# Startup reordered: small loads and exp first, LoRA loads on two semaphores, the first four tile splits interleaved with evacuation of the delta product on the Scalar engine

A Trainium2 kernel in raw Bass, reviewed for correctness before it was run.

## The reference

~~~python
import numpy as np
import jax
import jax.numpy as jnp
def _softmax(x, axis=-1):
    return jax.nn.softmax(x, axis=axis)
def _gelu(x):
    return jax.nn.gelu(x, approximate=True)
def _silu(x):
    return jax.nn.silu(x)
def _sigmoid(x):
    return jax.nn.sigmoid(x)
def _layernorm(x, axis=-1, eps=1e-05):
    m = jnp.mean(x, axis=axis, keepdims=True)
    v = jnp.var(x, axis=axis, keepdims=True)
    return (x - m) / jnp.sqrt(v + eps)
def _scatter_add(tgt, idx, src, axis=0):
    return tgt.at[idx].add(src)
def _segment_sum(src, seg, n):
    return jax.ops.segment_sum(src, seg, n)
kernel_name = 'mk_cond_resid_d4_seqx_r4_27de65'
def setup_inputs(seed: int=0):
    np.random.seed(seed)
    _w = jnp.asarray
    def _rec_inputs():
        import jax
        import jax.numpy as jnp
        _rk = jax.random.key(seed)
        x = -0.000125 + 0.9999 * jax.random.normal(jax.random.fold_in(_rk, 1), (8, 256, 1024), jnp.float32)
        _lenS = 256 - jax.random.randint(jax.random.fold_in(_rk, 7), (8,), 0, max(1, 256 // 4) + 1, jnp.int32)
        _lenS2 = 256 - jax.random.randint(jax.random.fold_in(_rk, 8), (8,), 0, max(1, 256 // 4) + 1, jnp.int32)
        condB_codebook = -0.0625 + 0.715345 * jax.random.normal(jax.random.fold_in(_rk, 11), (8,), jnp.float32)
        itok_B_0_7 = jax.random.randint(jax.random.fold_in(_rk, 12), (8,), 0, 8, jnp.int32)
        itok_B_0_23 = jax.random.randint(jax.random.fold_in(_rk, 13), (8,), 0, 24, jnp.int32)
        itok_B_0_15 = jax.random.randint(jax.random.fold_in(_rk, 14), (8,), 0, 16, jnp.int32)
        return (x, condB_codebook, itok_B_0_7, itok_B_0_23, itok_B_0_15)
    x, condB_codebook, itok_B_0_7, itok_B_0_23, itok_B_0_15 = _rec_inputs()
    def _L0_cond_setup():
        import jax, jax.numpy as jnp
        import numpy as np
        GROUP = 128
        LORA_ALPHA = 32.0
        LORA_RANK = 64
        key = jax.random.key(seed)
        k1, k2, k3, k4 = jax.random.split(key, 4)
        O, I = (1024, 1024)
        x = jax.random.normal(k1, (4, 512, I), dtype=jnp.float32)
        weight = jax.random.normal(k2, (O, I), dtype=jnp.float32) * 0.02
        wg = weight.reshape(O, I // GROUP, GROUP)
        scale_log = jnp.log(jnp.clip(jnp.max(jnp.abs(wg), axis=2, keepdims=True), 1e-05))
        codebook = jnp.array([-1.0, -0.25, 0.0, 1.0], dtype=jnp.float32)
        lora_A = jax.random.normal(k3, (LORA_RANK, I), dtype=jnp.float32) * 0.02
        lora_B = jax.random.normal(k4, (O, LORA_RANK), dtype=jnp.float32) * 0.02
        return {'x': x, 'weight': weight, 'scale_log': scale_log, 'codebook': codebook, 'lora_A': lora_A, 'lora_B': lora_B}
    _L0_cond_all = _L0_cond_setup()
    _L0_cond_in = {k: v for k, v in _L0_cond_all.items() if k in ('weight', 'scale_log', 'lora_A', 'lora_B')}
    del _L0_cond_all
    def _L1_cond_setup():
        import jax, jax.numpy as jnp
        import numpy as np
        TOP_K = 2
        LANG_BIAS = 5.0
        SCALING = 32.0 / 16.0
        LANGUAGE_PAD_ID = -1
        key = jax.random.key(seed)
        ks = jax.random.split(key, 6)
        B, T, D, O, E, R = (4, 512, 1024, 1024, 8, 16)
        x = jax.random.normal(ks[0], (B, T, D), dtype=jnp.float32)
        language_ids = jax.random.randint(ks[1], (B,), 0, E).astype(jnp.int64)
        W = jax.random.normal(ks[2], (O, D), dtype=jnp.float32) * (1.0 / np.sqrt(D))
        Wr = jax.random.normal(ks[3], (E, D), dtype=jnp.float32) * (1.0 / np.sqrt(D))
        A = jax.random.normal(ks[4], (E, R, D), dtype=jnp.float32) * (1.0 / np.sqrt(D))
        Bm = jax.random.normal(ks[5], (O, R), dtype=jnp.float32) * 0.0
        Bm = jnp.broadcast_to(Bm, (E, O, R)) + jax.random.normal(ks[5], (E, O, R), dtype=jnp.float32) * 0.02
        return {'x': x, 'language_ids': language_ids, 'W': W, 'Wr': Wr, 'A': A, 'B': Bm}
    _L1_cond_all = _L1_cond_setup()
    _L1_cond_in = {k: v for k, v in _L1_cond_all.items() if k in ('W', 'Wr', 'A', 'B')}
    del _L1_cond_all
    def _L2_cond_setup():
        import jax, jax.numpy as jnp
        import numpy as np
        R = 16
        ALPHA = 32
        SCALING = ALPHA / R
        SLOTS = 32
        IN_F = 1024
        OUT_F = 1024
        B, T = (8, 256)
        key = jax.random.key(seed)
        k1, k2, k3, k4, k5, k6 = jax.random.split(key, 6)
        x = jax.random.normal(k1, (B, T, IN_F), dtype=jnp.float32)
        adapter_mapping = jax.random.randint(k2, (B,), 0, SLOTS, dtype=jnp.int32)
        W = jax.random.normal(k3, (OUT_F, IN_F), dtype=jnp.float32) * 0.02
        b = jax.random.normal(k4, (OUT_F,), dtype=jnp.float32) * 0.02
        lora_As = jax.random.normal(k5, (SLOTS, IN_F, R), dtype=jnp.float32) * 0.02
        lora_Bs = jax.random.normal(k6, (SLOTS, R, OUT_F), dtype=jnp.float32) * 0.02
        return {'x': x, 'adapter_mapping': adapter_mapping, 'W': W, 'b': b, 'lora_As': lora_As, 'lora_Bs': lora_Bs}
    _L2_cond_all = _L2_cond_setup()
    _L2_cond_in = {k: v for k, v in _L2_cond_all.items() if k in ('W', 'b', 'lora_As', 'lora_Bs')}
    del _L2_cond_all
    def _L3_cond_setup():
        import jax, jax.numpy as jnp
        import numpy as np
        MAX_LORAS = 16
        IN, OUT = (1024, 1024)
        B, S = (8, 512)
        key = jax.random.key(seed)
        k1, k2, k3 = jax.random.split(key, 3)
        x = jax.random.normal(k1, (B, S, IN), dtype=jnp.float32)
        adapter_ids = jax.random.randint(k2, (B,), 0, MAX_LORAS)
        weight = jax.random.normal(k3, (MAX_LORAS, OUT, IN), dtype=jnp.float32) * 0.02
        return {'x': x, 'adapter_ids': adapter_ids, 'weight': weight}
    _L3_cond_all = _L3_cond_setup()
    _L3_cond_in = {k: v for k, v in _L3_cond_all.items() if k in ('weight',)}
    del _L3_cond_all
    return {'x': x, 'condB_codebook': condB_codebook, 'itok_B_0_7': itok_B_0_7, 'itok_B_0_23': itok_B_0_23, 'itok_B_0_15': itok_B_0_15, 'L0_cond_weight': _L0_cond_in['weight'], 'L0_cond_scale_log': _L0_cond_in['scale_log'], 'L0_cond_lora_A': _L0_cond_in['lora_A'], 'L0_cond_lora_B': _L0_cond_in['lora_B'], 'L1_cond_W': _L1_cond_in['W'], 'L1_cond_Wr': _L1_cond_in['Wr'], 'L1_cond_A': _L1_cond_in['A'], 'L1_cond_B': _L1_cond_in['B'], 'L2_cond_W': _L2_cond_in['W'], 'L2_cond_b': _L2_cond_in['b'], 'L2_cond_lora_As': _L2_cond_in['lora_As'], 'L2_cond_lora_Bs': _L2_cond_in['lora_Bs'], 'L3_cond_weight': _L3_cond_in['weight']}
def reference(x, condB_codebook, itok_B_0_7, itok_B_0_23, itok_B_0_15, L0_cond_weight, L0_cond_scale_log, L0_cond_lora_A, L0_cond_lora_B, L1_cond_W, L1_cond_Wr, L1_cond_A, L1_cond_B, L2_cond_W, L2_cond_b, L2_cond_lora_As, L2_cond_lora_Bs, L3_cond_weight):
    import jax
    import jax.numpy as jnp
    def _L0_cond_ref(x, weight, scale_log, codebook, lora_A, lora_B):
        import jax, jax.numpy as jnp
        import numpy as np
        GROUP = 128
        LORA_ALPHA = 32.0
        LORA_RANK = 64
        O, I = weight.shape
        lora_delta = lora_B @ lora_A * (LORA_ALPHA / LORA_RANK)
        cb = codebook / jnp.clip(jnp.max(jnp.abs(codebook)), 1e-08)
        scale = jnp.exp(scale_log)
        wg = (weight + lora_delta).reshape(O, I // GROUP, GROUP)
        normalized = wg / scale
        thresholds = (cb[:-1] + cb[1:]) * 0.5
        idx = jnp.searchsorted(thresholds, normalized, side='left')
        quantized = cb[idx]
        w = jax.lax.stop_gradient(quantized - normalized) + normalized
        w_q = (w * scale).reshape(O, I)
        w_eff = w_q + lora_delta
        return x @ w_eff.T
    def _L1_cond_ref(x, language_ids, W, Wr, A, B):
        import jax, jax.numpy as jnp
        import numpy as np
        TOP_K = 2
        LANG_BIAS = 5.0
        SCALING = 32.0 / 16.0
        LANGUAGE_PAD_ID = -1
        base = jnp.einsum('btd,od->bto', x, W)
        E = Wr.shape[0]
        logits = jnp.einsum('btd,ed->bte', x.astype(jnp.float32), Wr.astype(jnp.float32))
        expert_targets = language_ids
        valid = expert_targets >= 0
        tgt = jnp.where(valid, expert_targets, 0)
        bias = jax.nn.one_hot(tgt, E, dtype=logits.dtype) * LANG_BIAS
        bias = jnp.where(valid[:, None], bias, 0.0)
        logits = logits + bias[:, None, :]
        topw, topi = jax.lax.top_k(logits, TOP_K)
        weights = jax.nn.softmax(topw, axis=-1)
        gates = jnp.sum(jax.nn.one_hot(topi, E, dtype=weights.dtype) * weights[..., None], axis=-2)
        gates = gates.astype(x.dtype)
        h = jnp.einsum('btd,erd->bter', x, A)
        lora_out = jnp.einsum('bter,bte,eor->bto', h, gates, B)
        return base + SCALING * lora_out
    def _L2_cond_ref(x, adapter_mapping, W, b, lora_As, lora_Bs):
        import jax, jax.numpy as jnp
        import numpy as np
        R = 16
        ALPHA = 32
        SCALING = ALPHA / R
        SLOTS = 32
        IN_F = 1024
        OUT_F = 1024
        B, T = (8, 256)
        base_out = jnp.einsum('bti,oi->bto', x, W) + b
        A = lora_As[adapter_mapping]
        Bm = lora_Bs[adapter_mapping]
        lora_h = jnp.einsum('bti,bir->btr', x, A)
        lora_out = jnp.einsum('btr,bro->bto', lora_h, Bm)
        return base_out + lora_out * SCALING
    def _L3_cond_ref(x, adapter_ids, weight):
        import jax, jax.numpy as jnp
        import numpy as np
        MAX_LORAS = 16
        IN, OUT = (1024, 1024)
        B, S = (8, 512)
        w = weight[adapter_ids]
        return jnp.einsum('bsi,boi->bso', x, w)
    x = x + _L0_cond_ref(x, L0_cond_weight, L0_cond_scale_log, condB_codebook, L0_cond_lora_A, L0_cond_lora_B)
    x = x + _L1_cond_ref(x, itok_B_0_7, L1_cond_W, L1_cond_Wr, L1_cond_A, L1_cond_B)
    x = x + _L2_cond_ref(x, itok_B_0_23, L2_cond_W, L2_cond_b, L2_cond_lora_As, L2_cond_lora_Bs)
    x = x + _L3_cond_ref(x, itok_B_0_15, L3_cond_weight)
    return x
_drawn_inputs = setup_inputs
def setup_inputs(seed=0):
    import zlib
    import numpy as np
    out = dict(_drawn_inputs(seed))
    spreads = {}
    factors = {'L1_cond_Wr': 3.97, 'L2_cond_b': 7.196}
    for name, (base, spread) in spreads.items():
        noise = np.random.default_rng([zlib.crc32(name.encode()), seed]).standard_normal(out[name].shape)
        drawn = base * np.exp(spread * noise) if base else spread * noise
        out[name] = jnp.asarray(drawn.astype(out[name].dtype))
    for name, factor in factors.items():
        out[name] = (out[name] * factor).astype(out[name].dtype)
    return out
~~~

## The kernel before

This version passed the check below.

Parts that the change does not touch are left out, as marked.

~~~python
from contextlib import ExitStack
import concourse.bass as bass
from concourse import mybir
F32 = mybir.dt.float32
F32R = mybir.dt.float32r
I32 = mybir.dt.int32
ALU = mybir.AluOpType
ACT = mybir.ActivationFunctionType
AX_X = mybir.AxisListType.X
P = 128
D = 1024
KT = D // P
NB = 8
TB = 256
TG = 512
G = NB * TB // TG
NE = 8
R1 = 16
ER = NE * R1
R0 = 64
R2 = 16
NL = 8
U0 = D
UE = U0 + NB * R2
A0 = UE + R2
UO = A0 + ER + NE
EW = UO + R2
TW = ER + NE + R2
S1W = (UE - 0) // 3
S2W = 436
assert 3 * S1W == UE and 3 * S2W >= UO and 3 * S2W <= EW and S1W + P <= 512
RAW = 4
AHEAD = 2
TILES = [("bcat", 0)]
# ... lines 35 to 38 left out
LEVELS = NL - 1
BEATS = KT * LEVELS
def phase1_plan():
    plan, beat = [], 0
    def beats(n):
        nonlocal beat
        out = [("beat", b) for b in range(beat, min(beat + n, BEATS + LEVELS + 1))]
        beat += len(out)
        return out
    for n, (kind, t) in enumerate(TILES):
        if kind == "w1" and t % KT == 1 and t > KT:
            plan += [("evac", t // KT - 1)]
        plan += [("split", n)]
        if kind == "w1":
            plan += beats(1 if t < KT else 2)
# ... lines 54 to 58 left out
def build(nc, x, cb, lang, id2, id3, w0, scale_log, lora_a, lora_bt, w1, wrt, at, bcat,
          w2t, b, las, lbs, w3t, y):
    plan = phase1_plan()
    with ExitStack() as ctx:
        def sb(name, shape, dt):
            return ctx.enter_context(nc.sbuf_tensor(name, shape, dt))
        def sem(name):
            return ctx.enter_context(nc.semaphore(name))
        e_hi = sb("e_hi", [P, KT, EW], F32R)
        e_lo = sb("e_lo", [P, KT, EW], F32R)
        with ExitStack() as early:
            w0_n = early.enter_context(nc.sbuf_tensor("w0_n", [P, KT, D], F32))
            w0_delta = early.enter_context(nc.sbuf_tensor("w0_delta", [P, KT, D], F32))
# ... lines 72 to 74 left out
        ring_lo = sb("ring_lo", [P, 4, 512], F32R)
        raw = sb("raw", [P, RAW, D], F32)
        xraw = sb("xraw", [P, 2, D], F32)
        tmp = sb("tmp", [P, 6, 512], F32)
        bc_hi = sb("bc_hi", [P, D], F32R)
# ... lines 80 to 85 left out
        h2_tok = sb("h2_tok", [P, 4, 2 * R2], F32)
        g_tok = sb("g_tok", [P, 4, ER], F32)
        ident = sb("ident", [P, P], F32)
        wr_raw = sb("wr_raw", [P, KT, NE], F32)
        bias_col = sb("bias_col", [P, KT], F32)
        scl = sb("scl", [P, KT, NE], F32)
        rscl = sb("rscl", [P, KT, NE], F32)
        cbt = sb("cbt", [P, 6, NL], F32)
        cbs = sb("cbs", [P, 4], F32)
        thr = sb("thr", [P, NL], F32)
        dif = sb("dif", [P, NL], F32)
        iota_i = sb("iota_i", [P, NE], I32)
        iota_f = sb("iota_f", [P, NE], F32)
        lang_i = sb("lang_i", [P, NB], I32)
        lang_f = sb("lang_f", [P, NB], F32)
        lbias = sb("lbias", [P, NB, NE], F32)
        ids_sb = sb("ids_sb", [1, 2, NB], I32)
        lg = sb("lg", [P, 4, NE], F32)
        mx = sb("mx", [P, 4, 4], F32)
        gw = sb("gw", [P, 6, 4], F32)
        oh = sb("oh", [P, 3, 4, NE], F32)
        ps = ctx.enter_context(nc.psum_tensor("ps", [P, 8, 512], F32))
        x_hi = w0_hi[:, 0:4, :].rearrange("p a (c t) -> p (a c) t", t=TG)
        x_lo = w0_lo[:, 0:4, :].rearrange("p a (c t) -> p (a c) t", t=TG)
        x3_hi = w0_hi[:, 4:8, :].rearrange("p a (c t) -> p (a c) t", t=TG)
        x3_lo = w0_lo[:, 4:8, :].rearrange("p a (c t) -> p (a c) t", t=TG)
        gt_hi, gt_lo = bc_hi[:, 0:TG], bc_lo[:, 0:TG]
        bs_half = [bc_hi[0:96, TG:D], bc_lo[0:96, TG:D]]
        bs_raw = tmp[0:96, 4:6, :].rearrange("p a c -> p (a c)")
        acc = [tmp[:, 0:2, :], xraw[:, 0, :].rearrange("p (h c) -> p h c", h=2)]
        lvl = [tmp[:, 2:4, :], xraw[:, 1, :].rearrange("p (h c) -> p h c", h=2)]
        s_small = sem("s_small")
        s_ids = sem("s_ids")
        s_lora = sem("s_lora")
        lora_hi = sem("lora_hi")
        lora_lo = sem("lora_lo")
        s_w0t = [sem(f"s_w0_{t}") for t in range(KT)]
        s_raw = [sem(f"s_raw{i}") for i in range(RAW)]
        diag_done = sem("diag_done")
        hi_done = sem("hi_done")
        lo_done = sem("lo_done")
        lo_pool = sem("lo_pool")
        delta_mm = sem("delta_mm")
        delta_out = sem("delta_out")
        w1_used = sem("w1_used")
        bank_done = sem("bank_done")
        ev_hi = sem("ev_hi")
        ev_lo = sem("ev_lo")
        n_done = sem("n_done")
        q_acc = sem("q_acc")
        q_add = sem("q_add")
        q_ste = sem("q_ste")
        q_scaled = sem("q_scaled")
        q_diag = sem("q_diag")
        q_hi = sem("q_hi")
        q_lo = sem("q_lo")
        s_exp = sem("s_exp")
        s_set = sem("s_set")
        s_ident = sem("s_ident")
        s_iota = sem("s_iota")
        s_zero = sem("s_zero")
        s_x = [sem(f"s_x{i}") for i in range(2)]
        s_w3 = [sem(f"s_w3_{i}") for i in range(RAW)]
        s_bs = sem("s_bs")
        x_hi_done = sem("x_hi_done")
        x_lo_done = sem("x_lo_done")
        x_used = sem("x_used")
# ... lines 153 to 163 left out
        g_done = sem("g_done")
        gt_mm = sem("gt_mm")
        gt_hi_done = sem("gt_hi_done")
        gt_done = sem("gt_done")
        h2_mm = sem("h2_mm")
        h2_tok_done = sem("h2_tok_done")
        h2t_mm = sem("h2t_mm")
        h2_hi_done = sem("h2_hi_done")
        h2_done = sem("h2_done")
        x3_mm = sem("x3_mm")
        x3_hi_done = sem("x3_hi_done")
        x3_done = sem("x3_done")
        y_mm = sem("y_mm")
        y_free = sem("y_free")
        y_out = [sem(f"y_out{i}") for i in range(4)]
        block = ctx.enter_context(nc.Block())
        def raw_use(n):
            return n % RAW, 16 * (n // RAW + 1)
        as_n = TILES.index(("as", 0))
        def as_extra(n):
            return 16 * (NB - 1) if n >= as_n and n % RAW == as_n % RAW else 0
        def hi_count(n):
            return n + 1 + (n > TILES.index(("a", 0)))
        def diag_count(n):
            return sum(TILES[i][0] in ("w1", "w2") for i in range(n + 1))
        def by_pool(n):
            return TILES[n][0] == "w1" and TILES[n][1] >= KT and TILES[n][1] % 2 == 1
        def lo_of(n):
            return (lo_pool if by_pool(n) else lo_done), sum(by_pool(i) == by_pool(n) for i in range(n + 1))
        stack_b, stack_a, stack_al = br_hi[:, 0:D], br_lo[:, 0:D], e_lo[:, KT - 1, 0:D]
        SET_RSCL, SET_END = 1, 23
        Y_BANKS = [[3, 4, 5, 6], [0, 2, 1, 7]]
        X_CREDIT, W3_CREDIT, BS_CREDIT, Y_CREDIT = 2, 2 * RAW, 2, 16
        GATE_STEPS, GATE_DV = 21, 14
        @block.sync
        def _(sp):
            sp.dma_start(ids_sb[0:1, 0, :], id2.rearrange("(o n) -> o n", o=1)).then_inc(s_ids, 16)
            sp.dma_start(ids_sb[0:1, 1, :], id3.rearrange("(o n) -> o n", o=1)).then_inc(s_ids, 16)
            def small(dst, src):
                sp.dma_start(dst, src).then_inc(s_small, 16)
            def load_raw(n):
                kind, t = TILES[n]
                slot, _ = raw_use(n)
                if n >= RAW:
                    sp.wait_ge(*lo_of(n - RAW))
                k = t % KT
                if kind == "as":
                    for i in range(NB):
                        a = sp.value_load(ids_sb[0:1, 0, i:i + 1], min_val=0, max_val=las.shape[0] - 1)
                        sp.dma_start(raw[:, slot, i * P:(i + 1) * P],
                                     las[bass.ds(a, 1)].rearrange("a p c -> p (a c)")).then_inc(s_raw[slot], 16)
                else:
                    src = {"bcat": bcat, "a": at}.get(kind)
                    if src is None:
                        src = (w1 if kind == "w1" else w2t)[k * P:(k + 1) * P, :]
                    sp.dma_start(raw[:, slot, :], src).then_inc(s_raw[slot], 16)
            def load_w0(t):
                sp.dma_start(w0_n[:, t, :], w0[t * P:(t + 1) * P, :]).then_inc(s_w0t[t], 16)
            for half in (slice(0, R0), slice(R0, P)):
                sp.dma_start(xraw[half, 0, :], lora_bt).then_inc(s_lora, 16)
                sp.dma_start(xraw[half, 1, :], lora_a).then_inc(s_lora, 16)
            for n in range(RAW):
                load_raw(n)
            small(scl[:, :, :], scale_log)
            small(cbt[:, 0, :], cb.rearrange("(o n) -> o n", o=1).to_broadcast([P, NL]))
            small(lang_i[:, :], lang.rearrange("(o n) -> o n", o=1).to_broadcast([P, NB]))
            small(wr_raw[:, :, :], wrt)
            small(bias_col[:, :], b)
            load_w0(0)
            sp.wait_ge(s_ids, 32)
            w0_at = 1
            for n in range(RAW, len(TILES)):
                load_raw(n)
                if TILES[n][0] == "w1" and TILES[n][1] % 2 == 0 and w0_at < KT:
                    load_w0(w0_at)
                    w0_at += 1
            def load_x(g, i):
                sp.wait_ge(x_lo_done, 4 * g + i + 1)
                sp.dma_start(xraw[:, i % 2, :], x[bass.ds(g, 1), :, i * D:(i + 1) * D]
                             .rearrange("g p c -> p (g c)")).then_inc(s_x[i % 2], 16)
            def load_w3(g, j, k):
                slot = k % RAW
                a = sp.value_load(ids_sb[0:1, 1, bass.ds(2 * g + j, 1)], min_val=0,
                                  max_val=w3t.shape[0] - 1)
                sp.wait_ge(w3_lo, 2 * (16 * g + 8 * j + k + 1))
                sp.dma_start(raw[:, slot, :], w3t[bass.ds(a, 1), k * P:(k + 1) * P, :]
                             .rearrange("a p c -> p (a c)")).then_inc(s_w3[slot], 16)
            def load_bs(g):
                for j in range(2):
                    a = sp.value_load(ids_sb[0:1, 0, bass.ds(2 * g + j, 1)], min_val=0,
                                      max_val=lbs.shape[0] - 1)
                    sp.wait_ge(bs_done, 2 * (g + 1))
                    for c in range(3):
                        sp.dma_start(bs_raw[32 * c + R2 * j:32 * c + R2 * (j + 1), :],
                                     lbs[bass.ds(a, 1)].rearrange("a r c -> (a r) c")).then_inc(s_bs, 16)
            def group(g, last):
                load_bs(g)
                if not last:
                    load_x(g + 1, 0)
                    load_x(g + 1, 1)
                for k in range(KT):
                    load_w3(g, 0, k)
# ... lines 266 to 270 left out
            for i in range(4):
                load_x(0, i)
            with sp.Fori(0, G - 1) as g:
                group(g, False)
            group(G - 1, True)
        @block.gpsimd
        def _(pool):
# ... lines 278 to 294 left out
            def split_lo(n):
                t = TILES[n][1]
                sl = slice(2 * (t % 2), 2 * (t % 2) + 2)
                pool.wait_ge(hi_done, hi_count(n))
                pool.tensor_tensor(ring_lo[:, sl, :], raw[:, n % RAW, :].rearrange("p (h c) -> p h c", h=2),
                                   ring_hi[:, sl, :].bitcast(F32), ALU.subtract).then_inc(lo_pool, 1)
            def add_delta(j):
                pool.wait_ge(s_w0t[j], 16)
                pool.wait_ge(delta_out, 2 * (j + 1))
                pool.tensor_tensor(w0_n[:, j, :], w0_n[:, j, :], w0_delta[:, j, :], ALU.add).then_inc(n_done, 1)
            def make_n(j):
                if j == 0:
# ... lines 307 to 328 left out
            for kind, n in plan:
                if kind == "split":
                    if n + AHEAD < len(TILES) and TILES[n + AHEAD][0] in ("w1", "w2"):
                        add_identity(n + AHEAD)
                    if by_pool(n):
                        split_lo(n)
                if kind == "beat":
                    j, level = divmod(n, LEVELS)
                    if level == 0 and 0 < j <= KT:
                        ste(j - 1)
                    if level == 2 and j + 1 < KT:
                        add_delta(j + 1)
                    if level == 3 and j + 1 < KT:
                        make_n(j + 1)
                    if level == 5 and j > 0:
                        w0_identity(j - 1)
            def now(g):
                pool.wait_ge(h2_mm, g)
                for j, at_col in ((0, UE), (1, UO)):
                    cols = bass.ds(U0 + R2 * j + 2 * R2 * g, R2)
                    pool.tensor_copy(e_hi[:, :, at_col:at_col + R2], e_hi[:, :, cols]).then_inc(now_ready, 1)
                    pool.tensor_copy(e_lo[:, :, at_col:at_col + R2], e_lo[:, :, cols]).then_inc(now_ready, 1)
                    pool.tensor_copy(br_now_hi[:, j, :], br_hi[:, cols]).then_inc(now_ready, 1)
                    pool.tensor_copy(br_now_lo[:, j, :], br_lo[:, cols]).then_inc(now_ready, 1)
            def w3_identity(g, j, k):
                slot = k % RAW
                d = raw[:, slot, k * P:(k + 1) * P]
                pool.wait_ge(s_w3[slot], 16 * (4 * g + 2 * j + k // RAW + 1))
                pool.tensor_tensor(d, d, ident[:, :], ALU.add).then_inc(w3_diag, 1)
            def group(g, last):
                for j in range(2):
                    for k in range(KT):
                        w3_identity(g, j, k)
                        if j == 0 and k == 5 and not last:
                            now(g + 1)
            pool.wait_ge(ev_lo, 6 * KT)
            now(0)
            with pool.Fori(0, G - 1) as g:
                group(g, False)
            group(G - 1, True)
        @block.scalar
        def _(act):
            act.wait_ge(s_lora, 64)
            act.activation(stack_b, xraw[:, 0, :], ACT.Copy).then_inc(lora_hi, 1)
            act.activation(stack_a, xraw[:, 1, :], ACT.Copy).then_inc(lora_hi, 1)
            act.wait_ge(s_small, 16 * 5)
            act.activation(scl[:, :, :], scl[:, :, :], ACT.Exp).then_inc(s_exp, 1)
            for i in range(2 * KT):
                j, h = divmod(i, 2)
                act.wait_ge(delta_mm, i + 1)
                act.activation(w0_delta[:, j, h * 512:(h + 1) * 512], ps[:, i % 8, :], ACT.Copy,
                               scale=0.5).then_inc(delta_out, 1)
            def split_hi(n):
                kind, t = TILES[n]
                slot, landed = raw_use(n)
                src = raw[:, slot, :]
                act.wait_ge(s_raw[slot], landed + as_extra(n))
                if kind in ("w1", "w2"):
                    act.wait_ge(diag_done, diag_count(n))
                if kind == "w1":
                    if t >= 2:
                        q_old, k_old = divmod(t - 2, KT)
                        if k_old == KT - 1:
                            act.wait_ge(bank_done, KT * (q_old + 1))
                        else:
                            act.wait_ge(w1_used, (KT - 1) * q_old + k_old + 1)
                    dst = ring_hi[:, 2 * (t % 2):2 * (t % 2) + 2, :]
                    src = src.rearrange("p (h c) -> p h c", h=2)
                elif kind == "w2":
                    dst = e_hi[:, t, 0:D]
                elif kind == "bcat":
                    dst = bc_hi[:, :]
                elif kind == "as":
                    dst = e_hi[:, :, U0:UE].rearrange("p k (b r) -> p k b r", b=NB)
                    src = src.rearrange("p (b k r) -> p k b r", b=NB, k=KT)
                elif kind == "a":
                    dst = e_hi[:, :, A0:A0 + ER]
                    src = src.rearrange("p (k c) -> p k c", k=KT)
                act.activation(dst, src, ACT.Copy).then_inc(hi_done, 1)
                if kind == "a":
                    act.activation(e_hi[:, :, A0 + ER:UO], wr_raw[:, :, :], ACT.Copy).then_inc(hi_done, 1)
            def beat(b):
                j, level = divmod(b, LEVELS)
                if j < KT:
                    for h in range(2):
                        if level > 0:
                            act.wait_ge(q_acc, 14 * j + 2 * (level - 1) + h + 1)
                            act.activation(lvl[j % 2][:, h, :], acc[j % 2][:, h, :], ACT.Identity,
                                           bias=dif[:, LEVELS - 1 - level:LEVELS - level]).then_inc(q_add, 1)
                if level == 0 and 0 < j <= KT:
                    for h in range(2):
                        act.wait_ge(q_acc, 14 * (j - 1) + 2 * (LEVELS - 1) + h + 1)
                        act.activation(lvl[(j - 1) % 2][:, h, :], acc[(j - 1) % 2][:, h, :], ACT.Identity,
                                       bias=cbt[:, 1, 0:1]).then_inc(q_add, 1)
                if level == 6 and j > 0:
                    act.wait_ge(q_diag, j)
                    act.activation(w0_hi[:, j - 1, :].rearrange("p (h c) -> p h c", h=2),
                                   acc[(j - 1) % 2][:, :, :], ACT.Copy).then_inc(q_hi, 1)
            def evac(q):
                step, c0, w = chunk(q)
                for m in range(KT):
                    act.wait_ge(bank_done, KT * q + m + 1)
                    ins = act.activation(e_hi[:, m, c0:c0 + w], ps[:, m, 0:w], ACT.Copy)
                    if step == 0 and m < 3:
                        ins.then_inc(ev_hi, 1)
                        ins = act.activation(br_hi[:, c0 + m * P:c0 + (m + 1) * P], ps[:, m, w:w + P], ACT.Copy)
                    ins.then_inc(ev_hi, 1)
            def split_x(g, i):
                act.wait_ge(s_x[i % 2], 16 * (2 * g + i // 2 + 1))
                act.activation(x_hi[:, 2 * i:2 * i + 2, :], xraw[:, i % 2, :].rearrange("p (c t) -> p c t", c=2),
                               ACT.Copy).then_inc(x_hi_done, 1)
            act.wait_ge(s_set, SET_END)
            for kind, n in plan:
                if kind == "split":
                    split_hi(n)
                elif kind == "beat":
                    beat(n)
                elif kind == "evac":
                    evac(n)
                else:
                    act.wait_ge(w0_used, n + 1)
                    split_x(0, n)
            def split_w3(g, j, k):
                act.wait_ge(w3_diag, 16 * g + 8 * j + k + 1)
                for h in range(2):
                    old = 2 * k + h - 4
                    done = (2 * KT - 2) * (2 * g + j)
                    if old >= 0:
                        act.wait_ge(ring_free, done + (2 * KT - 2) + old + 1)
                    elif old < -2:
                        act.wait_ge(ring_free, done + (2 * KT - 2) + old + 3)
                    else:
                        act.wait_ge(y_mm, 4 * (2 * g + j) + 2 * (old + 3))
                    act.activation(ring_hi[:, (2 * k + h) % 4, :], raw[:, k % RAW, h * 512:(h + 1) * 512],
                                   ACT.Copy).then_inc(w3_hi, 1)
            def y_evac(g, j, i):
                n = 8 * g + 4 * j + i
                h, t = divmod(i, 2)
                act.wait_ge(y_mm, 4 + n + 1)
                act.wait_ge(y_out[i], Y_CREDIT + 16 * (2 * g + j))
                act.activation(tmp[:, i, :], ps[:, Y_BANKS[j][2 * t + h], :], ACT.Copy).then_inc(y_free, 1)
                act.wait_ge(y_free, KT + n + 1)
                act.dma_start(y[bass.ds(4 * g + 2 * j + t, 1), :, h * 512:(h + 1) * 512]
                              .rearrange("t p c -> p (t c)"), tmp[:, i, :]).then_inc(y_out[i], 16)
            def group(g, last):
                split_w3(g, 0, 0)
                split_w3(g, 0, 1)
# ... lines 476 to 479 left out
                for h in range(2):
                    act.activation(bs_half[h], bs_raw[:, h * 512:(h + 1) * 512], ACT.Copy).then_inc(bs_hi1, 1)
                act.wait_ge(gt_mm, g + 1)
                act.activation(gt_hi, ps[:, 7, :], ACT.Copy).then_inc(gt_hi_done, 1)
                act.wait_ge(h2_mm, g + 1)
                for j in range(2):
                    src = ps[:, 5 + j, 0:2 * TW].rearrange("p (t c) -> p t c", t=2)
                    src = src[:, :, 0:R2] if j == 0 else src[:, :, TW - R2:TW]
                    act.activation(h2_tok[:, 2 * j:2 * j + 2, R2 * j:R2 * (j + 1)], src, ACT.Copy,
                                   scale=2.0).then_inc(h2_tok_done, 1)
                act.wait_ge(h2t_mm, g + 1)
                act.activation(h2_k[0:32, :], ps[0:32, 7, :], ACT.Copy).then_inc(h2_hi_done, 1)
                act.activation(h2_k[32:64, :], ps[0:32, 7, :], ACT.Copy).then_inc(h2_hi_done, 1)
                for m in range(KT):
                    act.wait_ge(x3_mm, KT * g + m + 1)
                    act.activation(x3_hi[:, m, :], ps[:, m % 5, :], ACT.Identity,
                                   bias=bias_col[:, m:m + 1]).then_inc(x3_hi_done, 1)
                for k in range(2, KT):
                    split_w3(g, 0, k)
                    if k >= 4 and not last:
                        if k == 4:
                            act.wait_ge(x_used, g + 1)
# ... lines 502 to 517 left out
        def _(dve):
# ... lines 519 to 523 left out
            def minus(out, whole, hi):
                return dve.tensor_tensor(out, whole, hi.bitcast(F32), ALU.subtract)
            dve.memset(stack_al[R0:P, :].bitcast(F32), 0.0).then_inc(lora_lo, 1)
            dve.wait_ge(lora_hi, 1)
            minus(stack_b[R0:P, :], xraw[R0:P, 0, :], stack_b[R0:P, :]).then_inc(lora_lo, 1)
            dve.wait_ge(lora_hi, 2)
            minus(stack_al[0:R0, :], xraw[0:R0, 1, :], stack_a[0:R0, :]).then_inc(lora_lo, 1)
            dve.wait_ge(s_exp, 1)
            link(dve.reciprocal(rscl[:, :, :], scl[:, :, :]))
# ... lines 533 to 562 left out
            def split_lo(n):
# ... lines 564 to 567 left out
                if kind == "w1":
                    a, b_ = ring_lo, ring_hi
                    sl = slice(2 * (t % 2), 2 * (t % 2) + 2)
                    ins = minus(a[:, sl, :], src.rearrange("p (h c) -> p h c", h=2), b_[:, sl, :])
                elif kind == "w2":
                    if t == KT - 1:
                        dve.wait_ge(delta_mm, 2 * KT)
                    ins = minus(e_lo[:, t, 0:D], src, e_hi[:, t, 0:D])
                elif kind == "bcat":
# ... lines 577 to 588 left out
            def beat(b):
                j, level = divmod(b, LEVELS)
                if level == 0 and j > 1:
                    p = j - 2
                    dve.wait_ge(q_hi, p + 1)
# ... lines 594 to 596 left out
                if j < KT:
                    for h in range(2):
# ... lines 599 to 610 left out
                        ins.then_inc(q_acc, 1)
                if level == 4 and 0 < j <= KT:
                    p = j - 1
                    for h in range(2):
                        dve.wait_ge(q_ste, 4 * p + 2 * (h + 1))
                        for c in range(4):
                            cols = slice(c * P, (c + 1) * P)
                            ins = dve.scalar_tensor_tensor(
                                out=acc[p % 2][:, h, cols], in0=lvl[p % 2][:, h, cols],
                                scalar=scl[:, p, 4 * h + c:4 * h + c + 1],
                                in1=w0_delta[:, p, h * 512 + c * P:h * 512 + (c + 1) * P],
                                op0=ALU.mult, op1=ALU.add)
                        ins.then_inc(q_scaled, 1)
            def evac(q):
                step, c0, w = chunk(q)
                for m in range(KT):
                    extra = 3 if step else min(m, 3)
                    base = (KT + 3) * min(q, 3) + KT * max(q - 3, 0)
                    brs = step == 0 and m < 3
                    dve.wait_ge(ev_hi, base + m + 1 + (min(m, 3) if step == 0 else 0) + (1 if brs else 0))
                    ins = minus(e_lo[:, m, c0:c0 + w], ps[:, m, 0:w], e_hi[:, m, c0:c0 + w])
                    if brs:
                        cols = slice(c0 + m * P, c0 + (m + 1) * P)
                        ins = minus(br_lo[:, cols], ps[:, m, w:w + P], br_hi[:, cols])
                    ins.then_inc(ev_lo, 1)
                    if q == 5 and m in (0, KT - 1):
                        dve.wait_ge(ev_lo, KT * q + m + 1)
                        dve.sem_inc(y_free, 5 if m == 0 else KT - 5)
            def split_x(g, i):
                dve.wait_ge(x_hi_done, 4 * g + i + 1)
                minus(x_lo[:, 2 * i:2 * i + 2, :], xraw[:, i % 2, :].rearrange("p (c t) -> p c t", c=2),
                      x_hi[:, 2 * i:2 * i + 2, :]).then_inc(x_lo_done, 1)
            for kind, n in plan:
                if kind == "split" and not by_pool(n):
                    split_lo(n)
                elif kind == "beat":
                    beat(n)
                elif kind == "evac":
# ... lines 649 to 653 left out
                    if n == 2:
                        dve.wait_ge(*lo_of(len(TILES) - 1))
                        dve.sem_inc(w3_lo, W3_CREDIT)
                elif kind == "x":
                    split_x(0, n)
            def split_w3(g, j, k):
                for h in range(2):
                    n = 32 * g + 16 * j + 2 * k + h
                    dve.wait_ge(w3_hi, n + 1)
                    s4 = (2 * k + h) % 4
                    minus(ring_lo[:, s4, :], raw[:, k % RAW, h * 512:(h + 1) * 512],
                          ring_hi[:, s4, :]).then_inc(w3_lo, 1)
            def gating(g):
# ... lines 667 to 671 left out
                def tile(j, c0, c1):
                    return ps[:, 5 + j, 0:2 * TW].rearrange("p (t c) -> p t c", t=2)[:, :, c0:c1]
                h0 = [R2, 0]
                dve.wait_ge(t_done, g + 1)
# ... lines 676 to 703 left out
                for j in range(2):
                    for t in range(2):
                        step_ins = dve.tensor_tensor(
                            g_tok[:, 2 * j + t, :].rearrange("p (e r) -> p e r", e=NE),
                            ps[:, 5 + j, t * TW + h0[j]:t * TW + h0[j] + ER].rearrange("p (e r) -> p e r", e=NE),
                            oh[:, 2, 2 * j + t, :].unsqueeze(2).to_broadcast([P, NE, R1]), ALU.mult)
                        step_ins.then_inc(g_done, 1)
                assert n[0] == GATE_STEPS, n[0]
            def group(g, last):
# ... lines 713 to 719 left out
                dve.wait_ge(gt_hi_done, g + 1)
                minus(gt_lo, ps[:, 7, :], gt_hi).then_inc(gt_done, 1)
                dve.wait_ge(h2_hi_done, 2 * (g + 1))
                minus(h2_k[64:96, :], ps[0:32, 7, :], h2_k[0:32, :]).then_inc(h2_done, 1)
                for m in range(KT):
                    dve.wait_ge(x3_hi_done, KT * g + m + 1)
                    dve.scalar_tensor_tensor(out=x3_lo[:, m, :], in0=ps[:, m % 5, :], scalar=bias_col[:, m:m + 1],
                                             in1=x3_hi[:, m, :].bitcast(F32), op0=ALU.add,
                                             op1=ALU.subtract).then_inc(x3_done, 1)
                for k in range(2, KT):
                    split_w3(g, 0, k)
                    if k >= 4 and not last:
                        split_x(g + 1, k - 4)
                for k in range(KT):
# ... lines 734 to 738 left out
        def _(pe):
# ... lines 740 to 744 left out
            for i in range(2 * KT):
                j, h = divmod(i, 2)
                if i >= 8:
                    pe.wait_ge(delta_out, i - 7)
                b_cols, a_cols = slice(j * P, (j + 1) * P), slice(h * 512, (h + 1) * 512)
                pe.matmul(ps[:, i % 8, :], stack_b[:, b_cols], stack_a[:, a_cols], start=True, stop=False)
                pe.matmul(ps[:, i % 8, :], stack_b[:, b_cols], stack_al[:, a_cols], start=False,
                          stop=True).then_inc(delta_mm, 1)
            def run_chunk(q):
                step, c0, w = chunk(q)
                for k in range(KT):
                    rhs = (e_hi[:, k, c0:c0 + w], e_lo[:, k, c0:c0 + w])
                    if step == 0:
                        t = KT * q + k
                        if q == 0:
                            pe.wait_ge(*lo_of(TILES.index(("w2", k))))
                        if q == 2 and k == 0:
                            pe.wait_ge(*lo_of(TILES.index(("as", 0))))
                        pe.wait_ge(*lo_of(TILES.index(("w1", t))))
                        lhs = (ring_hi, ring_lo)
                    else:
                        pe.wait_ge(q_lo, k + 1)
                        if q == 5 and k == 0:
                            pe.wait_ge(*lo_of(TILES.index(("a", 0))))
                            pe.wait_ge(s_zero, 6)
                    for m in range(KT):
                        if k == 0:
                            if q > 0:
                                pe.wait_ge(ev_lo, KT * (q - 1) + m + 1)
                            else:
                                pe.wait_ge(delta_out, KT + m + 1)
                        if step == 0:
                            a = tuple(r[:, 2 * (t % 2) + m // 4, (m % 4) * P:(m % 4 + 1) * P] for r in lhs)
                        else:
                            a = (w0_hi[:, k, m * P:(m + 1) * P], w0_lo[:, k, m * P:(m + 1) * P])
                        ins = product(ps[:, m, 0:w], a, rhs, k == 0, k == KT - 1, skip_group_check=True)
                        if step == 0 and m < 3:
                            cols = slice(c0 + m * P, c0 + (m + 1) * P)
                            ins = product(ps[:, m, w:w + P],
                                          (bc_hi[:, k * P:(k + 1) * P], bc_lo[:, k * P:(k + 1) * P]),
                                          (e_hi[:, k, cols], e_lo[:, k, cols]), False, k == KT - 1,
                                          skip_group_check=True)
                        if k == KT - 1:
                            ins.then_inc(bank_done, 1)
                        elif step == 0 and m == KT - 1:
                            ins.then_inc(w1_used, 1)
                        elif q == 3 and k == 0 and m < 2:
                            ins.then_inc((ring_free, y_mm)[m], (2 * KT - 2, 4)[m])
                        elif q == 5 and k < 4 and m == KT - 1:
                            ins.then_inc(w0_used, 1)
            for q in range(6):
                run_chunk(q)
            def low_rank(g):
                pe.wait_ge(now_ready, 8 * (g + 1))
                pe.wait_ge(y_free, KT * g + 4)
                for k in range(KT):
                    for t in range(4):
                        j = t // 2
                        c0 = (UE, A0)[j]
                        rhs = (e_hi[:, k, c0:c0 + TW], e_lo[:, k, c0:c0 + TW])
                        cols = slice(t * P, (t + 1) * P)
                        ins = product(ps[:, 5 + j, (t % 2) * TW:(t % 2 + 1) * TW],
                                      (x_hi[:, k, cols], x_lo[:, k, cols]), rhs,
                                      k == 0 and t % 2 == 0, k == KT - 1, skip_group_check=True)
                ins.then_inc(t_done, 1)
            def x3_main(g, m):
# ... lines 811 to 814 left out
                for k in range(KT):
                    if m == 0 and k % 2 == 0:
                        pe.wait_ge(x_lo_done, X_CREDIT + 4 * g + k // 2 + 1)
                    cols = slice(m * P, (m + 1) * P)
                    ins = product(ps[:, m % 5, :], (e_hi[:, k, cols], e_lo[:, k, cols]),
                                  (x_hi[:, k, :], x_lo[:, k, :]), k == 0, False, skip_group_check=True)
                if m == KT - 1:
                    ins.then_inc(x_used, 1)
            def x3_gate(g, m):
                cols = slice(m * P, (m + 1) * P)
                product(ps[:, m % 5, :], (br_hi[:, cols], br_lo[:, cols]), (gt_hi, gt_lo), False, False,
                        skip_group_check=True)
# ... lines 827 to 894 left out
def kernel(**inputs):
# ... lines 896 to 922 left out
    aps = [nc.dram_tensor(k, v.shape, mb.dt.from_np(v.dtype), kind="ExternalInput").ap()
           for k, v in arrays.items()]
    y = nc.dram_tensor("y", (NB * TB // P, P, D), mb.dt.float32, kind="ExternalOutput").ap()
# ... lines 926 to 929 left out
~~~

## The change

The change shortens the startup of the kernel. The small tables are loaded first, so that `Exp` and the codebook setup begin early, and the two LoRA factors get a semaphore each, so that the copy of B need not wait for A. The Scalar engine then performs the high-part splits of the first four raw tiles between evacuations of the LoRA delta product, at the steps in `FIRST_SPLITS`, where it would otherwise wait on the Tensor engine. The later plan loop starts its own splits at the fifth tile.

~~~diff
--- before.py
+++ after.py
@@ -115,9 +115,10 @@
         acc = [tmp[:, 0:2, :], xraw[:, 0, :].rearrange("p (h c) -> p h c", h=2)]
         lvl = [tmp[:, 2:4, :], xraw[:, 1, :].rearrange("p (h c) -> p h c", h=2)]
         s_small = sem("s_small")
         s_ids = sem("s_ids")
-        s_lora = sem("s_lora")
+        s_lora_b = sem("s_lora_b")
+        s_lora_a = sem("s_lora_a")
         lora_hi = sem("lora_hi")
         lora_lo = sem("lora_lo")
         s_w0t = [sem(f"s_w0_{t}") for t in range(KT)]
         s_raw = [sem(f"s_raw{i}") for i in range(RAW)]
@@ -193,8 +194,9 @@
         stack_b, stack_a, stack_al = br_hi[:, 0:D], br_lo[:, 0:D], e_lo[:, KT - 1, 0:D]
         SET_RSCL, SET_END = 1, 23
         Y_BANKS = [[3, 4, 5, 6], [0, 2, 1, 7]]
         X_CREDIT, W3_CREDIT, BS_CREDIT, Y_CREDIT = 2, 2 * RAW, 2, 16
+        FIRST_SPLITS = [0, 6, 10, 14]
         GATE_STEPS, GATE_DV = 21, 14
         @block.sync
         def _(sp):
             sp.dma_start(ids_sb[0:1, 0, :], id2.rearrange("(o n) -> o n", o=1)).then_inc(s_ids, 16)
@@ -218,18 +220,19 @@
                         src = (w1 if kind == "w1" else w2t)[k * P:(k + 1) * P, :]
                     sp.dma_start(raw[:, slot, :], src).then_inc(s_raw[slot], 16)
             def load_w0(t):
                 sp.dma_start(w0_n[:, t, :], w0[t * P:(t + 1) * P, :]).then_inc(s_w0t[t], 16)
-            for half in (slice(0, R0), slice(R0, P)):
-                sp.dma_start(xraw[half, 0, :], lora_bt).then_inc(s_lora, 16)
-                sp.dma_start(xraw[half, 1, :], lora_a).then_inc(s_lora, 16)
-            for n in range(RAW):
-                load_raw(n)
             small(scl[:, :, :], scale_log)
             small(cbt[:, 0, :], cb.rearrange("(o n) -> o n", o=1).to_broadcast([P, NL]))
             small(lang_i[:, :], lang.rearrange("(o n) -> o n", o=1).to_broadcast([P, NB]))
             small(wr_raw[:, :, :], wrt)
             small(bias_col[:, :], b)
+            for half in (slice(0, R0), slice(R0, P)):
+                sp.dma_start(xraw[half, 0, :], lora_bt).then_inc(s_lora_b, 16)
+            for half in (slice(0, R0), slice(R0, P)):
+                sp.dma_start(xraw[half, 1, :], lora_a).then_inc(s_lora_a, 16)
+            for n in range(RAW):
+                load_raw(n)
             load_w0(0)
             sp.wait_ge(s_ids, 32)
             w0_at = 1
             for n in range(RAW, len(TILES)):
@@ -367,18 +370,14 @@
                 group(g, False)
             group(G - 1, True)
         @block.scalar
         def _(act):
-            act.wait_ge(s_lora, 64)
-            act.activation(stack_b, xraw[:, 0, :], ACT.Copy).then_inc(lora_hi, 1)
-            act.activation(stack_a, xraw[:, 1, :], ACT.Copy).then_inc(lora_hi, 1)
             act.wait_ge(s_small, 16 * 5)
             act.activation(scl[:, :, :], scl[:, :, :], ACT.Exp).then_inc(s_exp, 1)
-            for i in range(2 * KT):
-                j, h = divmod(i, 2)
-                act.wait_ge(delta_mm, i + 1)
-                act.activation(w0_delta[:, j, h * 512:(h + 1) * 512], ps[:, i % 8, :], ACT.Copy,
-                               scale=0.5).then_inc(delta_out, 1)
+            act.wait_ge(s_lora_b, 32)
+            act.activation(stack_b, xraw[:, 0, :], ACT.Copy).then_inc(lora_hi, 1)
+            act.wait_ge(s_lora_a, 32)
+            act.activation(stack_a, xraw[:, 1, :], ACT.Copy).then_inc(lora_hi, 1)
             def split_hi(n):
                 kind, t = TILES[n]
                 slot, landed = raw_use(n)
                 src = raw[:, slot, :]
@@ -436,11 +435,18 @@
             def split_x(g, i):
                 act.wait_ge(s_x[i % 2], 16 * (2 * g + i // 2 + 1))
                 act.activation(x_hi[:, 2 * i:2 * i + 2, :], xraw[:, i % 2, :].rearrange("p (c t) -> p c t", c=2),
                                ACT.Copy).then_inc(x_hi_done, 1)
+            for i in range(2 * KT):
+                if i in FIRST_SPLITS:
+                    split_hi(FIRST_SPLITS.index(i))
+                j, h = divmod(i, 2)
+                act.wait_ge(delta_mm, i + 1)
+                act.activation(w0_delta[:, j, h * 512:(h + 1) * 512], ps[:, i % 8, :], ACT.Copy,
+                               scale=0.5).then_inc(delta_out, 1)
             act.wait_ge(s_set, SET_END)
             for kind, n in plan:
-                if kind == "split":
+                if kind == "split" and n >= len(FIRST_SPLITS):
                     split_hi(n)
                 elif kind == "beat":
                     beat(n)
                 elif kind == "evac":
~~~

## The check

The check is the build for the chip, then a run in the instruction-level simulator with its race detector on. The run must end, and the outputs must be finite and agree with the reference within bounds. The ways it can end:

A. it passes
B. a data race: two accesses to the same memory (SBUF, PSUM or DRAM) that nothing orders, a PSUM bank conflict among them
C. a semaphore race: a wait that different increments can meet, or an increment or clear that is not ordered with a wait and can change what the wait sees
D. deadlock or hang: instructions wait on each other for ever, whether the build finds the cycle, the simulator stops, or the run times out
E. NaN or inf turns up in an output or on the way
F. wrong values: finite, but they differ from the reference by more than the check allows
G. a read of memory that was never written or still holds another tile's data, or an access out of bounds
H. the build refuses the kernel: no space, an operand or instruction that the hardware rules do not allow, or a check of the builder such as low-precision accumulation
I. the chip stops the program with an error

## The review, before the run

**LoRA loads.** `s_lora_b` and `s_lora_a` each receive two DMAs of 16, and each wait is for the full 32. Neither wait can be met by a partial landing. `lora_hi` still counts B first and A second, as the Vector engine's waits for 1 and 2 expect. Safe.

**Small loads and Exp.** Five DMAs raise `s_small` to 80, and the wait is `16 * 5`. `s_exp` now comes before `lora_hi`. The Vector engine waits on each by name, so the swap loses no ordering.

**Delta loop.** `delta_out` is still raised once per step, in order, by one engine. The Tensor engine's wait `delta_out, i - 7` for bank reuse is unchanged.

**Early splits inside the delta loop.** Steps 0, 6, 10 and 14 call `split_hi(0)` to `split_hi(3)`.
- They need `s_raw[0..3]`, which SP issues without a wait. For w1 or w2 tiles they also need `diag_done` from GpSimd.
- GpSimd adds the identity for tiles 2 and 3 at plan entries split 0 and split 1.
- Besides the load of w0 tile 0, which SP issues without a wait, the shown `add_delta(0)` needs only `delta_out >= 2`, and step 6 comes after six evacuations. No cycle is visible here.
- The destinations (`bc_hi`, `ring_hi`, `e_hi[:, t, 0:D]`) do not overlap `stack_b`, `stack_a` or `stack_al`, which live in `br_hi`, `br_lo` and `e_lo`.
- `hi_done` reaches 4 in tile order, so the consumers' `hi_count(n)` remains valid.

**Plan loop on the Scalar engine.** This is the place that deserves the least trust. The dispatch is now:

`if kind == "split" and n >= len(FIRST_SPLITS):` → `split_hi(n)`; `elif kind == "beat":`; `elif kind == "evac":`; `else:` → `act.wait_ge(w0_used, n + 1)` and `split_x(0, n)`.

The final `else` was written for "x" entries, the only kind left once split, beat and evac were tested. With the added condition, an entry `("split", 0)` fails the first test and both `elif`s, and so lands in the `else`. The same holds for splits 1, 2 and 3. They are not skipped; they are treated as x splits.

`phase1_plan` emits `("split", 0)` for `("bcat", 0)` as its first entry. After `act.wait_ge(s_set, SET_END)`, the Scalar engine's next instruction is therefore a wait for `w0_used >= 1`.

The shown increment of `w0_used` is in `run_chunk`, under `elif q == 5 and k < 4 and m == KT - 1`. The Tensor engine must finish chunks 0 to 4 first.
- Chunk 0 needs `lo_of` of all eight w2 tiles and of w1 tiles 0 to 7.
- With the bcat tile that is more than four tiles, and each low part waits on `hi_done`.
- `hi_done` stops at 4, since `split_hi(4)` comes later in the blocked Scalar stream.

The other engines then stop as well:
- The Vector engine stops no later than `split_lo(4)`, which needs `hi_done` of 5.
- SP then blocks in `load_raw(8)`, which waits on the low part of tile 4.
- The Tensor engine blocks in chunk 0.

Scalar waits for Tensor at chunk 5, Tensor waits for the low parts, and those wait for Scalar. The cycle closes on every run, whatever the timing.

If the wait could pass, `split_x(0, 0)` to `split_x(0, 3)` would also run twice, and `x_hi_done` would be raised four times too often. Execution never gets that far, so no race or wrong value is reached first.

**Build.** The names are defined before use and one semaphore is added. Operand shapes are those of the earlier version. Nothing new invites a refusal.

**Numerics.** The arithmetic is unchanged.

Chances: A 2%, B 1%, C 1%, D 94%, E 0%, F 1%, G 0%, H 1%, I 0%.

Forecast: D

## The result

The version deadlocked.

~~~text
DeadlockException: Deadlock detected!
simulate(): machine quiescent with 53 timeline(s) still parked — deadlock:
  core 0 I-1031: parked on SemWait { wait: SyncWait { sync_type: semaphore, id: 114, ant_name: Some("s_raw0"), wait_mode: sem_ge_imm, wait_value: Some(48), wait_reg: None }, receive_overhead_ns: 35 }
  core 0 I-1033: parked on DeviceAcquire { device: Engine { engine: Pool, component: WAIT_STAGE }, role: OTHER, parts: DeviceParts { mask: 65535, mode: 0 } }
  core 0 I-1400: parked on SemWait { wait: SyncWait { sync_type: semaphore, id: 151, ant_name: Some("w0_used"), wait_mode: sem_ge_imm, wait_value: Some(1), wait_reg: None }, receive_overhead_ns: 4 }
  core 0 I-2484: parked on SemWait { wait: SyncWait { sync_type: semaphore, id: 119, ant_name: Some("hi_done"), wait_mode: sem_ge_imm, wait_value: Some(5), wait_reg: None }, receive_overhead_ns: 7 }
  core 0 I-2486: parked on DeviceAcquire { device: Engine { engine: DVE, component: WAIT_STAGE }, role: OTHER, parts: DeviceParts { mask: 65535, mode: 0 } }
  core 0 I-2488: parked on DeviceAcquire { device: Engine { engine: DVE, component: WAIT_STAGE }, role: OTHER, parts: DeviceParts { mask: 65535, mode: 0 } }
  core 0 I-2490: parked on DeviceAcquire { device: Engine { engine: DVE, component: WAIT_STAGE }, role: OTHER, parts: DeviceParts { mask: 65535, mode: 0 } }
  core 0 I-2492: parked on DeviceAcquire { device: Engine { engine: DVE, component: WAIT_STAGE }, role: OTHER, parts: DeviceParts { mask: 65535, mode: 0 } }
  core 0 I-2494: parked on DeviceAcquire { device: Engine { engine: DVE, component: WAIT_STAGE }, role: OTHER, parts: DeviceParts { mask: 65535, mode: 0 } }
  core 0 I-2496: parked on DeviceAcquire { device: Engine { engine: DVE, component: WAIT_STAGE }, role: OTHER, parts: DeviceParts { mask: 65535, mode: 0 } }
  core 0 I-2498: parked on DeviceAcquire { device: Engine { engine: DVE, component: WAIT_STAGE }, role: OTHER, parts: DeviceParts { mask: 65535, mode: 0 } }
  core 0 I-2500: parked on DeviceAcquire { device: Engine { engine: DVE, component: WAIT_STAGE }, role: OTHER, parts: DeviceParts { mask: 65535, mode: 0 } }
  core 0 I-2508: parked on DeviceAcquire { device: Engine { engine: DVE, component: ISSUE_QUEUE }, role: OTHER, parts: DeviceParts { mask: 65535, mode: 0 } }
  core 0 I-3517: parked on DeviceAcquire { device: Engine { engine: PE, component: WAIT_STAGE }, role: OTHER, parts: DeviceParts { mask: 65535, mode: 0 } }
  core 0 I-3517: parked on SemWait { wait: SyncWait { sync_type: semaphore, id: 120, ant_n
~~~

## The repair

A later version passed the same check. Against the failing version:

~~~diff
--- before.py
+++ after.py
@@ -439,20 +439,21 @@
             for i in range(2 * KT):
                 if i in FIRST_SPLITS:
                     split_hi(FIRST_SPLITS.index(i))
                 j, h = divmod(i, 2)
                 act.wait_ge(delta_mm, i + 1)
                 act.activation(w0_delta[:, j, h * 512:(h + 1) * 512], ps[:, i % 8, :], ACT.Copy,
                                scale=0.5).then_inc(delta_out, 1)
             act.wait_ge(s_set, SET_END)
             for kind, n in plan:
-                if kind == "split" and n >= len(FIRST_SPLITS):
-                    split_hi(n)
+                if kind == "split":
+                    if n >= len(FIRST_SPLITS):
+                        split_hi(n)
                 elif kind == "beat":
                     beat(n)
                 elif kind == "evac":
                     evac(n)
                 else:
                     act.wait_ge(w0_used, n + 1)
                     split_x(0, n)
             def split_w3(g, j, k):
                 act.wait_ge(w3_diag, 16 * g + 8 * j + k + 1)
~~~

## Why

**The lines.** The change put a second condition into the first test of the Scalar engine's plan loop:

`if kind == "split" and n >= len(FIRST_SPLITS):`

The chain ends in an `else` that does not name its kind:

`act.wait_ge(w0_used, n + 1)` and `split_x(0, n)`.

Before the change, an entry that reached the `else` was neither split, beat nor evac. Now a split entry with `n` of 0, 1, 2 or 3 fails the first test, fails both `elif` tests, and is handled as an x entry. These tiles have already been split in the delta loop, so the author's code needed to do nothing for them here.

**The order in code.** On the Scalar engine, the misrouted `("split", 0)` is the first plan entry, since `TILES` begins with `("bcat", 0)`. It emits `act.wait_ge(w0_used, 1)`. The call `split_hi(4)`, which would make the fifth increment of `hi_done`, comes later in the same stream.

On the Tensor engine, `run_chunk(0)` is the first chunk, after the delta products. It waits with `pe.wait_ge(*lo_of(TILES.index(("w2", k))))` and `pe.wait_ge(*lo_of(TILES.index(("w1", t))))`. The increments of `w0_used` come later, under `elif q == 5 and k < 4 and m == KT - 1`.

**Who waits for whom.**
- Scalar waits for `w0_used`, which Tensor, in the code shown, raises only in chunk 5.
- Tensor waits in chunk 0 for low parts. That chunk needs eight w2 tiles and eight w1 tiles, and only tiles 0 to 3 have a high part.
- Vector's low part of tile 4 waits for `hi_count(4)`, which is 5.
- `hi_done` stands at 4, and the next increment lies behind Scalar's wait. The cycle is closed.

**The message.** It shows `w0_used` with value 1 and `hi_done` with value 5, as counted. An ordinary `("x", 0)` entry would also wait for 1. The `hi_done` wait rules it out: Scalar has not reached the fifth split, and the earlier version, which passed, could not have had an x entry before it.

`s_raw0` with value 48 fits tile 8, since `16 * (8 // 4 + 1)` is 48 in slot 0. SP loads tile 8 only after `sp.wait_ge(*lo_of(n - RAW))`, the low part of tile 4. The next entry in the list is parked on the Pool engine, so the waiter is probably Pool adding an identity ahead of time. The body of `add_identity` is left out.

The Tensor entry is cut after `id: 120`. Ids 114 to 119 run from `s_raw0` to `hi_done` in order of declaration, which makes 120 `lo_done`. The parks on `WAIT_STAGE` and `ISSUE_QUEUE` show instructions queued for the engines, not further causes.

**The repair.** It tests `if kind == "split":` alone and nests `if n >= len(FIRST_SPLITS):` below it. The first four split entries now end in that branch and emit nothing. The `else` again receives only x entries. This removes the false wait itself, along with four surplus `split_x` calls, so it is a cure.

No other line changed. The load order, the two LoRA semaphores, `FIRST_SPLITS` and the splits inside the delta loop remain in the version that passed, so none of them is the cause.

**Not settled.** The extract does not show the value of Tensor's wait or SP's own park. What would follow if the false wait were met was not run.

## On a chip

It would do harm on a chip: the cycle consists of semaphore waits that no engine can meet in program order, so the kernel would not finish on any timing. This rests on the code, and the Trainium skill, "Debugging Trainium Hangs", gives unsatisfiable semaphore waits as a cause of kernel hangs; a chip run was not run.

## The review in hindsight

The review named the cause and the letter. The deciding step was to carry the entry `("split", 0)` through every arm of the changed chain instead of reading the new condition as a skip: "They are not skipped; they are treated as x splits." It then found where `w0_used` is raised and compared that place with the count of `hi_done`. The message bears out its numbers, 1 for `w0_used` and 5 for `hi_done`.

Two smaller points remain. The sentence "GpSimd adds the identity for tiles 2 and 3 at plan entries split 0 and split 1" states as fact something that depends on the kinds of those tiles, and the rest of `TILES` is left out. The look-ahead of `AHEAD` also never reaches tile 1, so an identity for it, if needed, must come from lines not shown; the review did not say so. The later version keeps the early splits and passes, so the conclusion of safety there holds.

The review did not place the GpSimd engine in the final stop. The forecast did not need it.

## What to carry to other kernels

When a condition is added to one arm of an `if`/`elif` chain, carry each newly excluded value through the remaining arms to the end. A closing `else` that stands for one unnamed kind will take it if no arm before it does. When work is moved earlier, check what its old place in the loop still emits, waits included, and whether later instructions of that engine relied on a wait that is gone. For any wait that turns up in a new place, find the increment and ask whether its engine can get there without something that comes later in the waiter's own stream.
